# A change to a kernel

A Trainium2 kernel in raw Bass. Each change is traced through the code before it is run; then its result is given, and at the end why.

## The inputs

From the reference program:

~~~python
kernel_name = 'mk_audio_tower_d2_tok_audfeat1024_r4_d2a8c1'
~~~

The reference program's inputs, by name, type and shape:

~~~text
x: float32 [8, 750, 128]
L0_tok_W: float32 [256, 256]
L0_tok_b: float32 [256]
L0_tok_gamma: float32 [256]
L0_tok_beta: float32 [256]
L0_attn_Wq: float32 [256, 1024]
L0_attn_Wk: float32 [256, 1024]
L0_attn_Wv: float32 [256, 1024]
L0_attn_Wo: float32 [1024, 256]
L0_attn_bo: float32 [256]
L0_ffn_router_w: float32 [256, 4]
L0_ffn_router_b: float32 [4]
L0_ffn_w1: float32 [4, 256, 1024]
L0_ffn_w3: float32 [4, 256, 1024]
L0_ffn_w2: float32 [4, 1024, 256]
L1_attn_phazor_real: float32 [256]
L1_attn_phazor_imag: float32 [256]
L1_attn_phazor_init_real: float32 [256]
L1_attn_phazor_init_imag: float32 [256]
L1_attn_last_conv_real: float32 [256]
L1_attn_last_conv_imag: float32 [256]
L1_ffn_w_gate: float32 [768, 256]
L1_ffn_w_up: float32 [768, 256]
L1_ffn_w_down: float32 [256, 768]
~~~

## The kernel

This version passes the check below. Parts that the changes do not touch are left out, as marked.

~~~python
from contextlib import ExitStack
import numpy as np
import concourse.bass as bass
from concourse import mybir
from concourse.alu_op_type import AluOpType as ALU
F32 = mybir.dt.float32
F32R = mybir.dt.float32r
BF16 = mybir.dt.bfloat16
ACT = mybir.ActivationFunctionType
AX_X = mybir.AxisListType.X
AX_XY = mybir.AxisListType.XY
P = 128
# ... lines 13 to 17 left out
DIM = 256
# ... lines 19 to 32 left out
def scopes(nc, made=None):
    ctx = ExitStack()
    sb = lambda name, shape, dt=F32: ctx.enter_context(nc.sbuf_tensor(name, shape, dt))
    def sem(name):
        s = ctx.enter_context(nc.semaphore(name))
        if made is not None:
            made.append(s)
        return s
    return ctx, sb, sem
# ... lines 42 to 53 left out
        sb("before", [P, P], BF16), sb("ones_b", [P, P], BF16), sb("slot_base", [P, EXPERTS]))}
def tokens_in(nc, psum, a, consts, ident, vec, decay, first, weights, h0_rows, x_dram, tables, cos, made):
    ctx, sb, sem = scopes(nc, made)
    with ctx:
# ... lines 58 to 76 left out
        loaded = [sem(f"tok_loaded{b}") for b in range(BATCH)]
        arrived = [sem(f"{n}_arrived") for n in matrices]
        stored = [sem(f"tok_stored{u}") for u in range(3)]
        x_stored = [sem(f"tok_x_stored{u}") for u in range(2)]
        summed, std_made, rstd_made = ([sem(f"tok_{n}{i}") for i in range(2)] for n in ("summed", "std_made", "rstd_made"))
        (w_in, rows_in, tok_made, y_made, h_scaled, h_gained, h_made, x_made, x_turned, x_high, x_kept, w_high, w_low_dve,
         w_low_pool, step, decayed, rooted, prepared, cleared, tables_in) = (
            sem(f"tok_{n}") for n in
            "w_in rows_in tok_made y_made h_scaled h_gained h_made x_made x_turned x_high x_kept w_high w_low_dve "
            "w_low_pool step decayed rooted prepared cleared tables_in".split())
        SPLIT_FROM = 2
        x_parts, rows, bo = tables["x_parts"], tables["x_rows"], tables["attn_bo"]
        here = lambda b: 0 <= b < BATCH
        def kept_in(b, part):
            return x_parts[:, b, part, :, :] if b < 2 else xt[:, b % 2, part, :, :]
# ... lines 92 to 94 left out
        with nc.Block() as block:
            @block.sync
            def _(sp):
# ... lines 98 to 111 left out
                for i in range(BATCH + 4):
                    if here(i):
# ... lines 114 to 127 left out
            def _(pe):
# ... lines 129 to 150 left out
                for i in range(BATCH + 3):
                    if here(i):
                        tokens(i)
                    if here(i - 3):
                        turn(i - 3)
            @block.scalar
            def _(act):
# ... lines 158 to 196 left out
                act.wait_ge(cleared, 3)
                for i in range(BATCH + 3):
                    if here(i):
                        deviation(0, i)
                    if here(i - 2):
                        deviation(1, i - 2)
                    if here(i):
                        scale_tokens(i)
                    if here(i - 2):
                        scale_rows(i - 2)
                    if here(i - 3):
# ... lines 208 to 211 left out
            def _(dve):
# ... lines 213 to 217 left out
                def first_turns():
# ... lines 219 to 246 left out
                    for part, part_of in enumerate(("re", "im")):
                        last = dve.tensor_tensor(first[:, part, :], c[part_of], c["unit"], ALU.mult)
# ... lines 249 to 251 left out
                    dve.tensor_copy(tables["before"][:], tables["before_f"][:])
# ... lines 253 to 297 left out
                for i in range(BATCH + 4):
                    if here(i):
                        biased(i)
                        stat(0, i, y[:, i % 2, :, :])
                    if here(i - 4):
# ... lines 303 to 305 left out
                    if here(i - 2):
                        dve.wait_ge(h_made, i - 1)
                        stat(1, i - 2, h[:, (i - 2) % 3, :, :])
                    if here(i):
                        inverse(0, i, h_scaled)
                    if here(i - 2):
# ... lines 312 to 315 left out
            def _(pool):
# ... lines 317 to 328 left out
                for b in range(3):
                    pool.memset(h[:, b, 2, :], 0.0).then_inc(cleared, 1)
                pool.wait_ge(rows_in, 16)
                for i in range(BATCH + 1):
                    if here(i):
# ... lines 334 to 360 left out
SPLIT_JOBS = [(e, k) for e in range(EXPERTS) for k in range(len(KEPT_SPLIT))]
SPLIT_BATCHES = range(1, 1 + len(SPLIT_JOBS) // 2)
SHARED_COLS = 5 * TOK + 2 * (3 * P + TOK)
def attention(nc, psum, h0_rows, x_dram, weights, a, consts, ident, x_slots, h_rows, onehot, where, shared, raw_w, w_in,
              split_w, scattered, tables, made):
    ctx, sb, sem = scopes(nc, made)
    with ctx:
        T = TILES
        x, sin, bo, rows, mask, ident_b, w, bias, cm, ids, before, ones_b, base = (tables[n] for n in TABLES)
        wq, wk, wv = ([w.rearrange("p (c n) -> p c n", c=2) for w in weights[n]] for n in range(3))
        wo = [w.rearrange("p (c n) -> p c n", c=PAIRS) for w in weights[3]]
        v = [sb(f"v_{part}", [P, TILES, PAIRS, 3 * HEAD], F32R) for part in ("high", "low")]
        qk = [sb(f"qk_{part}", [P, 2, 2, TOK], F32R) for part in ("high", "low")]
        raw, swapped = (shared[:, 2 * TOK * i:2 * TOK * (i + 1)].rearrange("p (u n) -> p u n", u=2) for i in range(2))
        rotated = sb("rotated", [P, AHEAD_ROWS, TOK])
        cos = shared[:, 4 * TOK:5 * TOK]
        neg_max = sb("neg_max", [P, 2, 4])
        row_sum = sb("row_sum", [P, 2, 4])
        inv_sum = sb("inv_sum", [P, 2, 2, TILES])
        inv_wide = sb("inv_wide", [P, 2, TILES, P])
        inv_rows = sb("inv_rows", [P, TOK])
        PROBS_AT = [0, P, 3 * P]
        probs = shared[:, 5 * TOK:SHARED_COLS].rearrange("p (u n) -> p u n", u=2)
        pt = [sb(f"pt_{part}", [P, 2, 2, TOK], F32R) for part in ("high", "low")]
        o = [sb(f"o_{part}", [P, PAIRS, TOK], F32R) for part in ("high", "low")]
        whole = sb("whole_w", [P, CHUNK_COLS])
        parts = [x[:].rearrange("p u k n -> p (u k n)")[:, 0:CHUNK_COLS] for x in pt]
        resid = sb("resid", [P, T, DIM])
        h = sb("attn_h", [P, T, DIM])
        xt = sb("router_x", [P, 2, TOK])
        holder = sb("holder", [P, 2 * PAIRS])
        stats = sb("row_stats", [P, T, 6])
        moments = sb("row_moments", [P, T, 2])
        std = sb("row_std", [P, T])
        warm = sb("exp_warm", [P, 1])
        rstd = sb("row_rstd", [P, T])
        shift = sb("row_shift", [P, T])
        odds = sb("odds", [P, 2, T, EXPERTS])
        top = sb("odds_top", [P, T])
        gt = sb("odds_gt", [P, T, EXPERTS, EXPERTS])
        eq = sb("odds_eq", [P, T, EXPERTS, EXPERTS])
        rank = sb("rank", [P, T, EXPERTS])
        chosen = sb("chosen", [P, 2, T, EXPERTS], BF16)
        total = sb("odds_total", [P, T])
        slot = sb("slot", [P, T, EXPERTS])
        slot_sum = sb("slot_sum", [P, T])
        slots = sb("slots", [P, 2, 2, T])
        slots_u = sb("slots_u", [P, 2, 2, T], mybir.dt.uint32)
        fill = sb("fill", [P, EXPERTS, CAPACITY // TILE_SLOTS])
        count = sb("tile_count", [P, EXPERTS])
        upto = sb("upto", [P, EXPERTS, EXPERTS])
        ends = sb("tile_ends", [P, EXPERTS])
        past = resid[:, 0, 0:EXPERT_TILES * EXPERTS].rearrange("p (t e) -> p t e", e=EXPERTS)
        place = resid[:, 1, 0:2 * EXPERT_TILES].rearrange("p (k t) -> p k t", k=2)
        owner = resid[:, 1, 2 * EXPERT_TILES:3 * EXPERT_TILES]
        start_of = resid[:, 1, 3 * EXPERT_TILES:4 * EXPERT_TILES]
        slots_cleared = sem("slots_cleared")
        whole_in, parts_high, parts_low, parts_stored = (sem(f"split_w_{n}") for n in ("in", "high", "low", "stored"))
        (summed, std_made, rstd_made, x_made, x_turned, xt_kept, logits_made, odds_read, shifted, odds_made,
         chosen_made, prefix_made, prefix_read, gates_made, slots_made, bo_added, table_made, step_made, h_stored) = (
            sem(f"route_{n}") for n in
            "summed std_made rstd_made x_made x_turned xt_kept logits_made odds_read shifted odds_made "
            "chosen_made prefix_made prefix_read gates_made slots_made bo_added table_made step_made h_stored".split())
        x_loaded = [sem(f"attn_x_loaded{u}") for u in range(2)]
        (resid_in, cleared, v_made, v_high, v_low, proj_made,
         proj_read, swap_made, rope_made, rot_made, qk_high, qk_ready, scores_made, max_made, exp_made,
         inv_made, inv_spread, inv_kept, o_scaled, turned, pt_high, pt_ready, mixed, o_high, o_ready, out_made, out_kept) = (
            sem(n) for n in
            "resid_in cleared v_made v_high v_low proj_made "
            "proj_read swap_made rope_made rot_made qk_high qk_ready scores_made max_made exp_made "
            "inv_made inv_spread inv_kept o_scaled turned pt_high pt_ready mixed o_high o_ready out_made out_kept".split())
        CR_READ, CR_ROT, CR_SCORES, CR_EXP, CR_TURN, CR_PT, CR_MIX, CR_O, CR_QK = 1, 2, 4, 1, 2, 1, 2, 1, 2
        CLEARED = 6
        BANK_PROJ, BANK_O, BANK_PT = 7, 6, 4
        LAST = BATCH - 1
        ROUTE_X, ROUTE_LOGITS, ROUTE_PREFIX = (3, 4), 5, 7
        SCATTER_AT = {5: ((0, 0), (0, 1)), 7: ((1, 0),), 9: ((1, 1),), 11: ((2, 0),), 13: ((2, 1),)}
        LEAD = 3
        TILE_ORDER = (2, 0, 1)
        VALUE_ORDER = (2, 0, 1)
        three = ((0, 0), (0, 1), (1, 0))
        swap = [i ^ 1 for i in range(32)]
        def score_bank(par, it):
            if it == 2:
                return psum[0:TILE_ROWS[2], 2 + par, 0:TOK]
            return psum[:, par, P * it:P * it + P * (it + 1)]
        def both_scores(it):
            if it == 2:
                return psum[0:TILE_ROWS[2], 2:4, 0:TOK]
            return psum[:, 0:2, P * it:P * it + P * (it + 1)]
        def probs_t(j):
            return (0, 0, TOK) if j == 0 else (1, 0, TOK - P) if j == 1 else (1, TOK - P, TOK - 2 * P)
        def turned_inverse(it):
            return psum[:, (BANK_PT, BANK_PT + 1, BANK_O)[it], TOK:TOK + TILE_ROWS[it]]
        def padded(part, t, half):
            rows = v[part][0:TILE_ROWS[t], t, 4 * half:4 * half + 4, :]
            return rows.rearrange("p c (k n) -> p c k n", k=3)[:, :, 0:3:2, :]
        def values_bank(t, half):
            return psum[0:TILE_ROWS[t], 2 * t + half, :].rearrange("p (c k n) -> p c k n", c=4, k=2)
        def out_bank(b, t):
            at = ((0, 1, 2) if b == LAST else (6, 7, 6))[t]
            return psum[0:TILE_ROWS[t], at, 0:DIM]
        def turned_bank(b, c):
            return psum[:, (4 + c) if b == LAST else BANK_PROJ, 0:TOK]
        def logits(b):
            return psum[:, 3 if b == LAST else BANK_PROJ, 0:T * EXPERTS].rearrange("p (t e) -> p t e", e=EXPERTS)
        def prefix(b):
            return psum[:, BANK_O if b == LAST else BANK_PROJ, 0:(T + 1) * EXPERTS].rearrange("p (t e) -> p t e", e=EXPERTS)
        const = lambda name: moe_const(cm, name)
        with nc.Block(no_gpsimd_drain=True) as block:
            @block.sync
            def _(sp):
                def load_whole(j):
                    e, k = SPLIT_JOBS[j]
                    if j:
                        sp.wait_ge(parts_low, j)
                    sp.dma_start(whole[:], a["experts"][e, KEPT_SPLIT[k], :, :]).then_inc(whole_in, 16)
                def store_parts(j):
                    e, k = SPLIT_JOBS[j]
                    sp.wait_ge(parts_low, j + 1)
                    for part in range(2):
                        sp.dma_start(split_w[e, k, :, part, :], parts[part].bitcast(F32)).then_inc(parts_stored, 16)
                for b in range(BATCH + 1):
                    if b == 1:
                        load_whole(0)
                    if b in SPLIT_BATCHES:
                        store_parts(2 * b - 2)
                        load_whole(2 * b - 1)
                        store_parts(2 * b - 1)
# ... lines 490 to 501 left out
                    if b == 0:
                        sp.dma_start(h_rows[TOKENS:TOKENS + TILE_SLOTS, :],
                                     a["c_slots"][0:TILE_SLOTS, 0:DIM]).then_inc(slots_cleared, 16)
                        for e in range(EXPERTS):
                            sp.dma_start(x_slots[e * CAPACITY:(e + 1) * CAPACITY, :],
                                         a["c_slots"]).then_inc(slots_cleared, 16)
# ... lines 508 to 517 left out
                sp.wait_ge(slots_cleared, 16 * (EXPERTS + 1))
                sp.wait_ge(h_stored, 32 * BATCH)
            @block.tensor
            def _(pe):
# ... lines 522 to 524 left out
                pe.wait_ge(cleared, CLEARED)
# ... lines 526 to 542 left out
                        pe.wait_ge(prefix_read, b - 1)
                    if 2 * LEAD <= n and b:
                        seventh_read(pe, b, (n - 1) // 2 - LEAD)
                    wqk = (wq, wk)[k]
                    for i, (hw, hx) in enumerate(three):
                        for half in range(2):
                            last = pe.matmul(psum[:, BANK_PROJ, 0:TOK], wqk[hw][:, half, P * c:P * (c + 1)],
                                             x[:, m % 2, hx, half, :], start=(i == half == 0),
                                             stop=(i == 2 and half == 1))
                    last.then_inc(proj_made, 1)
                def scores(b, c):
                    pe.wait_ge(exp_made, 16 * b + 2 * c + CR_EXP)
                    for it in range(TILES):
                        ni = TILE_ROWS[it]
                        for half in range(2):
                            for par in range(2):
                                r = slice(HEAD * par, HEAD * (par + 1))
                                pe.matmul(score_bank(par, it)[:, P * it:P * it + ni], ident_b[r, half, 0:ni],
                                          mask[r, half, 0:ni], start=(it != 1 and half == 0), stop=False,
                                          skip_group_check=True)
                    pe.wait_ge(qk_ready, 16 * b + 2 * c + 2 + CR_QK)
                    for it in TILE_ORDER:
                        ni = TILE_ROWS[it]
                        nj = P * it + ni
                        for i, (hq, hk) in enumerate(three):
                            for par in range(2):
                                r = slice(HEAD * par, HEAD * (par + 1))
                                last = pe.matmul(score_bank(par, it), qk[hq][r, c % 2, 0, P * it:P * it + ni],
                                                 qk[hk][r, c % 2, 1, 0:nj], start=False, stop=(i == 2),
                                                 skip_group_check=True)
                        if it != 0:
                            last.then_inc(scores_made, 1)
                def turn(b, h):
                    pe.wait_ge(exp_made, 16 * b + h + 1 + CR_EXP)
                    pe.wait_ge(pt_ready, 16 * b + h + CR_PT)
                    if h % 2 == 0 and 16 * b + h:
                        pe.wait_ge(inv_kept, 2 * (8 * b + h // 2) - 1)
                    for j in range(TILES):
                        bank, col, _ = probs_t(j)
                        for it in range(j, TILES):
                            ni, nj = TILE_ROWS[it], TILE_ROWS[j]
                            at, src = col + P * (it - j), PROBS_AT[it] + P * j
                            last = pe.transpose(psum[0:nj, BANK_PT + bank, at:at + ni],
                                                probs[0:ni, h % 2, src:src + nj], ident[0:ni, 0:ni])
                    if h % 2:
                        pe.wait_ge(inv_spread, 8 * b + h // 2 + 1)
                        last = turn_inverse(b, h // 2, (0, 1))
                    last.then_inc(turned, 1)
                def turn_inverse(b, c, tiles):
                    for it in tiles:
                        ni = TILE_ROWS[it]
                        last = pe.transpose(turned_inverse(it), inv_wide[0:ni, c % 2, it, :], ident[0:ni, 0:ni])
                    return last
                def mix(b, h):
                    c, par = h // 2, h % 2
                    pe.wait_ge(pt_ready, 16 * b + h + 1 + CR_PT)
                    if par == 0:
                        pe.wait_ge(o_ready, 8 * b + c + CR_O)
                        if c == 0 and b:
                            pe.wait_ge(out_kept, T * b)
                        turn_inverse(b, c, (2,))
                    for j in range(TILES):
                        bank, col, n = probs_t(j)
                        nj = TILE_ROWS[j]
                        for i, (hv, hp) in enumerate(three):
                            last = pe.matmul(psum[:, BANK_O, P * j:TOK],
                                             v[hv][0:nj, j, c, HEAD * par:HEAD * par + P],
                                             pt[hp][0:nj, par, bank, col:col + n],
                                             start=(par == i == j == 0),
                                             stop=(par == 1 and i == 2 and j == TILES - 1))
                    last.then_inc(mixed, 1)
                def values(b, tiles):
                    for t in tiles:
                        for half in range(2):
                            for i, (hw, hx) in enumerate(three):
                                for c in range(2):
                                    last = pe.matmul(psum[0:TILE_ROWS[t], 2 * t + half, :],
                                                     x[:, b % 2, hx, c, P * t:P * t + TILE_ROWS[t]],
                                                     wv[hw][:, c, BANK * half:BANK * (half + 1)],
                                                     start=(i == c == 0), stop=(i == 2 and c == 1))
                            last.then_inc(v_made, 1)
                def output(b, t, pairs=range(PAIRS)):
                    n = TILE_ROWS[t]
                    for i, (hw, ho) in enumerate(three):
                        for c in pairs:
                            last = pe.matmul(out_bank(b, t), o[ho][:, c, P * t:P * t + n], wo[hw][:, c, :],
                                             start=(i == c == 0), stop=(i == 2 and c == PAIRS - 1),
                                             skip_group_check=True)
                    if pairs[-1] == PAIRS - 1:
                        last.then_inc(out_made, 1)
                def turn_rows(b, c):
                    pe.wait_ge(x_made, T * (b + 1))
                    for k in range(T):
                        n = TILE_ROWS[k]
                        last = pe.transpose(turned_bank(b, c)[:, P * k:P * k + n], rows[0:n, b % 2, k, P * c:P * (c + 1)],
                                            ident[0:n, 0:n])
                    last.then_inc(x_turned, 1)
                def logit(b):
                    pe.wait_ge(xt_kept, 2 * (b + 1))
                    for k in range(T):
                        n = TILE_ROWS[k]
                        for c in range(2):
                            last = pe.matmul(logits(b)[0:n, k, :], xt[:, c, P * k:P * k + n], w[:, c, :],
                                             start=(c == 0), stop=(c == 1))
                    last.then_inc(logits_made, 1)
                def ahead_of(b):
                    pe.wait_ge(chosen_made, b + 1)
                    for k in range(T + 1):
                        some = range(min(k + 1, T))
                        for j in some:
                            n = TILE_ROWS[j]
                            m = TILE_ROWS[k] if k < T else P
# ... lines 655 to 728 left out
            def _(act):
# ... lines 730 to 817 left out
                    turned_high(b, 2 * c + 1)
                    if more or c + 1 < PAIRS:
                        exps(b, 2 * c + 2, (0, 1))
                        exps(b, 2 * c + 3, TILE_ORDER)
                    if more or ahead <= 2 * PAIRS:
                        qk_split(b, ahead - 1)
                    if projects:
                        qk_split(b, ahead)
                    if c + 1 == PAIRS:
                        out_high(b, c)
                    if b and c == ROUTE_LOGITS:
                        odds_exp(b - 1)
                act.wait_ge(cleared, CLEARED)
                for n in range(2 * LEAD):
                    if n % 2 == 0:
                        raw_copy(0, n)
                    if 0 < n < 2 * LEAD - 1:
                        qk_split(0, n - 1)
                exps(0, 0, TILE_ORDER)
                exps(0, 1, TILE_ORDER)
                qk_split(0, 2 * LEAD - 2)
                for b in range(BATCH):
                    begin(b)
                    for c in range(PAIRS):
                        step(b, c, b < LAST)
                deviation(LAST)
                scale_rows(LAST, range(T))
                keep_turned(LAST, 0)
                keep_turned(LAST, 1)
                odds_exp(LAST)
            @block.gpsimd
            def _(pool):
                pool.sem_inc(rot_made, CR_ROT)
                pool.sem_inc(qk_ready, CR_QK)
                def qk_split(b, n):
                    c, k = n // 2 % 2, n % 2
                    pool.wait_ge(qk_high, 16 * b + n + 1)
                    pool.tensor_tensor(qk[1][:, c % 2, k, :], rotated[:, n % AHEAD_ROWS, :],
                                       qk[0][:, c % 2, k, :].bitcast(F32), ALU.subtract).then_inc(qk_ready, 1)
                def split_part(j):
                    pool.wait_ge(parts_high, j + 1)
                    pool.tensor_tensor(parts[1], whole[:], parts[0].bitcast(F32), ALU.subtract).then_inc(parts_low, 1)
                def scatter(b, pieces):
                    u = b % 2
                    if b == 0:
                        pool.wait_ge(slots_cleared, 16 * (EXPERTS + 1))
                    pool.wait_ge(slots_made, b + 1)
                    pool.wait_ge(gates_made, b + 1)
                    pool.wait_ge(x_made, T * (b + 1))
                    for k, j in pieces:
                        n = TILE_ROWS[k]
                        pool.indirect_dma_start(
                            x_slots, bass.IndirectOffsetOnAxis(ap=slots_u[0:n, u, j, k:k + 1], axis=0),
                            rows[0:n, u, k, :], None).then_inc(scattered[u], 16)
                for part in range(2):
                    pool.memset(v[part].rearrange("p t c (k n) -> p (t c) k n", k=3)[:, :, 1, :].bitcast(F32), 0.0).then_inc(cleared, 1)
                for b in range(BATCH):
                    for n in range(2 * PAIRS):
                        k, m = n % AHEAD_ROWS, 16 * b + n
                        if n % 2 == 0:
                            pool.wait_ge(proj_read, m + 1 + CR_READ)
                            pool.wait_ge(qk_ready, m - 1 + CR_QK)
                            pool.tensor_tensor(rotated[:, k, :], raw[:, n // 2 % 2, :], cos[:], ALU.mult).then_inc(rope_made, 1)
                        pool.wait_ge(swap_made, m + 1)
                        pool.tensor_tensor(swapped[:, n % 2, :], swapped[:, n % 2, :], sin[:], ALU.mult).then_inc(rope_made, 1)
                        if n % 2:
                            pool.wait_ge(proj_read, m + 1 + CR_READ)
                        pool.wait_ge(rope_made, m + 1 + m // 2 + 1)
                        pool.tensor_tensor(rotated[:, k, :], rotated[:, k, :], swapped[:, n % 2, :],
                                           ALU.add).then_inc(rot_made, 1)
                        if n or b:
                            qk_split(b, n - 1)
                        if n == 2 * LEAD - 1 and b in SPLIT_BATCHES:
                            split_part(2 * b - 2)
                            split_part(2 * b - 1)
                        if b >= 2 and n in SCATTER_AT:
                            scatter(b - 2, SCATTER_AT[n])
                qk_split(LAST, 2 * PAIRS - 1)
                for b in (LAST - 1, LAST):
                    scatter(b, [(k, j) for k in range(T) for j in range(2)])
                for u in range(2):
                    pool.wait_ge(scattered[u], 16 * T * BATCH)
            @block.vector
            def _(dve):
                dve.sem_inc(pt_ready, CR_PT)
                dve.sem_inc(o_ready, CR_O)
                dve.memset(row_sum[:], 1.0).then_inc(cleared, 1)
                dve.memset(psum[:, BANK_PT:BANK_PT + 2, 0:TOK], 0.0).then_inc(cleared, 1)
                dve.memset(neg_max[:], 0.0).then_inc(cleared, 1)
                dve.memset(moments[:], 1.0).then_inc(cleared, 1)
                dve.wait_ge(cleared, CLEARED)
                def swap_pairs(b, n):
                    m, k = 16 * b + n, n % AHEAD_ROWS
                    if n % 2 == 0:
                        dve.wait_ge(proj_read, m + 1 + CR_READ)
                        dve.memset(holder[:, n % (2 * PAIRS):n % (2 * PAIRS) + 1], 0.0)
                        dve.stream_shuffle(swapped[:, 0, :], raw[:, n // 2 % 2, :], swap).then_inc(swap_made, 1)
                        return
                    dve.wait_ge(proj_made, m + 1)
                    if m >= 2:
                        dve.wait_ge(rot_made, m - 1 + CR_ROT)
                    if m >= AHEAD_ROWS:
                        dve.wait_ge(qk_ready, m - AHEAD_ROWS + 1 + CR_QK)
                    dve.memset(holder[:, n % (2 * PAIRS):n % (2 * PAIRS) + 1], 0.0)
                    dve.stream_shuffle(swapped[:, 1, :], psum[:, BANK_PROJ, 0:TOK], swap).then_inc(swap_made, 1)
                    dve.tensor_tensor(rotated[:, k, :], psum[:, BANK_PROJ, 0:TOK], cos[:], ALU.mult).then_inc(proj_read, 1)
                def maxima(b, c):
                    for it in TILE_ORDER:
                        ni = TILE_ROWS[it]
                        if it != 1:
                            dve.wait_ge(scores_made, 16 * b + 2 * c + (1 if it == 2 else 2) + CR_SCORES)
# ... lines 929 to 1119 left out
def expert_tiles(nc, psum, a, x_slots, h_rows, onehot, where, raw, w_in, split_w, added, ident, vec, first, turn, feed, up_gate, down,
                 spent, made):
    ctx, sb, sem = scopes(nc, made)
    with ctx:
        RAW, RING = RAW_CHUNKS, CHUNKS
        xin = sb("slot_rows", [P, 2, BLOCKS, ROW])
        xt = [sb(f"slots_{part}", [P, 2, 2, TILE_SLOTS], F32R) for part in ("high", "low")]
        both = sb("expert_w", [P, RING, 2, CHUNK_COLS], F32R)
        w = [both[:, :, part, :] for part in range(2)]
        silu = sb("silu", [P, 2, TILE_SLOTS])
        act_f = sb("expert_act", [P, 2, TILE_SLOTS])
        act_hl = [sb(f"expert_act_{part}", [P, 2, TILE_SLOTS], F32R) for part in ("high", "low")]
# ... lines 1132 to 1139 left out
        wq_in = [sem(f"q_w_in{m}") for m in range(3)]
        wq_step, wq_made, wq_turned, wq_high, wq_low = (
            sem(f"q_w_{n}") for n in ("step", "made", "turned", "high", "low"))
# ... lines 1143 to 1156 left out
        def group_dst(n, part):
            dst = groups[n][2][part]
            return dst if len(dst.shape) == 3 else dst.rearrange("p (k n) -> p k n", k=GROUP)
        split_in = [sem(f"expert_split_in{k}") for k in range(len(KEPT_SPLIT))]
# ... lines 1161 to 1165 left out
        x_in = [sem(f"slots_in{u}") for u in range(2)]
        (w_high, w_low, x_turned, x_high, x_low, up_made, silu_made, act_made, high_made, low_made, down_made, y_kept,
         picked_made, gate_made, ids_kept, doubled) = (
            sem(f"expert_{n}") for n in
# ... lines 1170 to 1172 left out
        with nc.Block(no_gpsimd_drain=True) as block:
# ... lines 1174 to 1321 left out
            def _(dve):
# ... lines 1323 to 1369 left out
                def double_turns(s, h):
                    n = 2 ** s
                    k = min(n, TOK - n)
                    for part in range(2):
                        last = dve.tensor_scalar(turn_tmp[:, part, 0:k], turn[:, 1 - part, h, 0:k],
                                                 turn[:, 1, h, n - 1:n], None, ALU.mult)
                    follow(last)
                    for part, op in ((0, ALU.subtract), (1, ALU.add)):
                        last = dve.scalar_tensor_tensor(turn[:, part, h, n:n + k], turn[:, part, h, 0:k],
                                                        turn[:, 0, h, n - 1:n], turn_tmp[:, part, 0:k], ALU.mult, op)
                    follow(last)
                def feeds(h):
                    pr, pi = vec["L1_attn_phazor_init_real"], vec["L1_attn_phazor_init_imag"]
                    for part, start in enumerate((pi, pr)):
                        last = dve.tensor_scalar(turn_tmp[:, part, :], turn[:, 1, h, :], start[:, h:h + 1], None, ALU.mult)
                    follow(last)
                    for part, (start, op) in enumerate(((pr, ALU.add), (pi, ALU.subtract))):
                        last = dve.scalar_tensor_tensor(feed[:, part, h, :], turn[:, 0, h, :], start[:, h:h + 1],
                                                        turn_tmp[:, part, :], ALU.mult, op)
# ... lines 1389 to 1453 left out
def recurrence(nc, psum, norm, peaks, h_rows, late_rows, consts, ident, vec, decay, turn, feed, spent, made):
    ctx, sb, sem = scopes(nc, made)
    with ctx:
        T = TILES
        h = sb("late_h", [P, BATCH, T, DIM])
# ... lines 1459 to 1467 left out
        joined = sb("joined", [P, 2, T, DIM])
# ... lines 1469 to 1475 left out
        h_in = [sem(f"rec_h_in{b}") for b in range(BATCH)]
        stored = [sem(f"rec_stored{u}") for u in range(2)]
        (summed, std_made, rstd_made, x_made, x_turned, fed_re, fed_im, scanned, turned_back, join_made, join_kept,
         summed2, std2_made, rstd2_made, y_made, y_turned, norm_kept, peak_made, step, prepared) = (
            sem(f"rec_{n}") for n in
# ... lines 1481 to 1483 left out
        here = lambda b: 0 <= b < BATCH
        def join_bank(b, k):
            return psum[0:TILE_ROWS[k], BANK_J + 2 * (b % 2) + k // 2, DIM * (k % 2):DIM * (k % 2) + DIM]
        with nc.Block() as block:
            @block.sync
            def _(sp):
# ... lines 1490 to 1493 left out
                for b in range(BATCH):
                    sp.wait_ge(join_kept, T * (b + 1))
                    many, few = token_rows(late_rows, b)
                    sp.dma_start(many, joined[:, b % 2, 0:2, :]).then_inc(stored[b % 2], 16)
                    sp.dma_start(few, joined[0:TILE_ROWS[2], b % 2, 2, :]).then_inc(stored[b % 2], 16)
# ... lines 1499 to 1501 left out
            def _(pe):
# ... lines 1503 to 1513 left out
                def join(b):
# ... lines 1515 to 1518 left out
                    for k in range(T):
                        n, at = TILE_ROWS[k], join_bank(b, k)
                        for c in range(HALVES):
                            for part in range(2):
                                pe.matmul(at[:, P * c:P * (c + 1)], state[:, u, part, c, P * k:P * k + n],
                                          (ident, minus)[part][:], start=(c == part == 0), stop=False,
# ... lines 1525 to 1541 left out
                for i in range(BATCH + 2):
                    if here(i - 1):
                        join(i - 1)
                    if here(i - 2):
                        turn_y(i - 2)
                    if here(i + 2):
                        turn_x(i + 2)
            @block.scalar
            def _(act):
# ... lines 1551 to 1564 left out
                def keep_join(b):
                    if b >= 2:
                        act.wait_ge(stored[b % 2], 32 * (b // 2))
                    for k in range(T):
                        act.wait_ge(join_made, T * b + min(T, k // 2 * 2 + 2))
                        act.activation(joined[0:TILE_ROWS[k], b % 2, k, :], join_bank(b, k), ACT.Copy).then_inc(join_kept, 1)
# ... lines 1571 to 1574 left out
                def normalise2(b):
# ... lines 1576 to 1580 left out
                    for k in range(T):
                        n = TILE_ROWS[k]
                        last = act.activation(y[0:n, u, k, :], joined[0:n, u, k, :], ACT.Identity,
                                              scale=rstd2[0:n, u, k:k + 1], bias=shift2[0:n, u, k:k + 1])
                    last.then_inc(y_made, 1)
                def keep_norm(b):
                    act.wait_ge(y_turned, b + 1)
                    act.activation(norm[:, :, tokens_of(b)], psum[:, BANK_N:BANK_N + 2, 0:TOK], ACT.Copy).then_inc(norm_kept, 1)
                act.wait_ge(prepared, 1)
                for b in range(2):
                    deviation(b)
                    normalise(b)
                for i in range(BATCH + 2):
                    if here(i + 2):
                        deviation(i + 2)
                    if here(i - 2):
                        deviation2(i - 2)
                    if here(i + 2):
                        normalise(i + 2)
                    if here(i - 1):
                        keep_join(i - 1)
                    if here(i - 2):
                        normalise2(i - 2)
                        keep_norm(i - 2)
            @block.vector
            def _(dve):
                done = [0]
                def link(ins):
                    done[0] += 1
                    ins.then_inc(step, 1)
                    dve.wait_ge(step, done[0])
                def stat(b):
                    u = b % 2
                    dve.wait_ge(h_in[b], 32)
                    for k in range(T):
                        last = dve.bn_stats(stats[0:TILE_ROWS[k], u, k, :], h[0:TILE_ROWS[k], b, k, :])
                    link(last)
                    for k in range(T):
                        dve.bn_aggr(moments[0:TILE_ROWS[k], u, k, :], stats[0:TILE_ROWS[k], u, k, :]).then_inc(summed, 1)
                def inverse(b):
                    u = b % 2
                    dve.wait_ge(std_made, b + 1)
                    if b >= 2:
                        dve.wait_ge(x_made, b - 1)
                    link(dve.reciprocal(rstd[:, u, :], std[:, u, :]))
                    dve.scalar_tensor_tensor(shift[:, u, :], moments[:, u, :, 0], -1.0, rstd[:, u, :],
                                             ALU.mult, ALU.mult).then_inc(rstd_made, 1)
                def feeding(b, k):
                    u = b % 2
                    dve.wait_ge(x_turned, b + 1)
                    dve.tensor_tensor(fed[:, u, k, :, :], psum[:, BANK_X:BANK_X + 2, 0:TOK], feed[:, k, :, :],
                                      ALU.mult).then_inc((fed_re, fed_im)[k], 1)
                def scan(b, k):
                    u = b % 2
                    dve.wait_ge((fed_re, fed_im)[k], b + 1)
                    if b >= 2:
                        dve.wait_ge(join_made, T * (b - 1))
                    for c in range(HALVES):
                        last = dve.tensor_tensor_scan(state[:, u, k, c, :], decay[:, c:c + 1].broadcast_to((P, TOK)),
                                                      fed[:, u, k, c, :], lasts[k][:, c:c + 1], ALU.mult, ALU.add)
                    last.then_inc(scanned, 1)
                def stat2(b):
                    u = b % 2
                    dve.wait_ge(join_kept, T * (b + 1))
                    for k in range(T):
                        last = dve.bn_stats(stats2[0:TILE_ROWS[k], u, k, :], joined[0:TILE_ROWS[k], u, k, :])
                    link(last)
                    for k in range(T):
                        dve.bn_aggr(moments2[0:TILE_ROWS[k], u, k, :], stats2[0:TILE_ROWS[k], u, k, :]).then_inc(summed2, 1)
                def inverse2(b):
                    u = b % 2
                    dve.wait_ge(std2_made, b + 1)
                    if b >= 2:
                        dve.wait_ge(y_made, b - 1)
                    link(dve.reciprocal(rstd2[:, u, :], std2[:, u, :]))
                    dve.scalar_tensor_tensor(shift2[:, u, :], moments2[:, u, :, 0], -1.0, rstd2[:, u, :],
                                             ALU.mult, ALU.mult).then_inc(rstd2_made, 1)
                def peak(b):
                    u, n = b % 2, TILE_ROWS[2]
                    dve.wait_ge(y_made, b + 1)
                    dve.tensor_reduce(peaks[:, 2 * b:2 * b + 1], y[:, u, 0:2, :], AX_XY, ALU.max, apply_absolute_value=True)
                    dve.tensor_reduce(peaks[0:n, 2 * b + 1:2 * b + 2], y[0:n, u, 2, :], AX_X, ALU.max,
                                      apply_absolute_value=True).then_inc(peak_made, 1)
                dve.memset(moments[:], 1.0)
                dve.memset(moments2[:], 1.0)
                dve.memset(peaks, 0.0)
                link(dve.tensor_scalar(minus[:], ident[:], -1.0, None, ALU.mult))
                dve.sem_inc(prepared, 1)
                stat(0)
                inverse(0)
                stat(1)
                inverse(1)
                for k in range(2):
                    feeding(0, k)
                for i in range(BATCH + 3):
                    if here(i):
                        scan(i, 0)
                    if here(i + 2):
                        stat(i + 2)
                    if here(i - 2):
                        stat2(i - 2)
                    if here(i + 2):
                        inverse(i + 2)
                    if here(i):
                        scan(i, 1)
                    if here(i - 2):
                        inverse2(i - 2)
                    if here(i + 1):
                        for k in range(2):
                            feeding(i + 1, k)
                    if here(i - 3):
                        peak(i - 3)
            @block.gpsimd
            def _(pool):
                def turn_back(b, k):
                    u = b % 2
                    pool.wait_ge(scanned, 2 * b + k + 1)
                    pool.tensor_tensor(state[:, u, k, :, :], state[:, u, k, :, :], turn[:, k, :, :],
                                       ALU.mult).then_inc(turned_back, 1)
                for s in spent:
                    pool.sem_clear(s)
                for i in range(BATCH):
                    for k in range(2):
                        turn_back(i, k)
MAGIC = 1.5 * 2.0 ** 23
ACT_MAX = 32767.0
WEIGHT_MAX = 7.0
SIG_STEPS = 65536.0
SIG_MAGIC = MAGIC / SIG_STEPS
TINY = 1e-12
QCHUNKS = QFFN // P
QCOLS = QFFN * DIM // P
UPS = 3
GROUP = 3
BLOCKS_IN_GROUP = GROUP * P // QBLOCK
def weight_groups(up_gate, down):
    groups = []
    for m in range(2):
        for c in range(HALVES):
            for g in range(0, QCHUNKS, GROUP):
                groups.append((m * QCOLS + g * DIM + c * P, DIM,
                               [up_gate[k][:, c, m * QFFN + g * P:m * QFFN + (g + GROUP) * P] for k in range(2)]))
    for m in range(HALVES):
        for g in range(0, QCHUNKS, GROUP):
            groups.append((2 * QCOLS + m * QFFN + g * P, P,
                           [down[k][:, g:g + GROUP, m * P:(m + 1) * P] for k in range(2)]))
    return groups
def quantised_ffn(nc, psum, norm, up, peaks_x, a, consts, ident, up_gate, down, late_rows, out):
    ctx, sb, sem = scopes(nc)
    up_dram = nc.dram_tensor("up_spill", [P, QCHUNKS, TOKENS], F32, kind="Internal").ap()
    three = ((0, 0), (0, 1), (1, 0))
    with ctx:
        half = lambda m: (slice(UNIT * (m % 2), UNIT * (m % 2) + UNIT), tokens_of(m // 2))
        WIDE = QCHUNKS * TOK
        UNIT, UNITS, RING = QCHUNKS // 2, 2 * BATCH, 4
        areas = [sb(f"q_tokens_{part}", [P, HALVES * TOKENS], F32R) for part in ("high", "low")]
        high, low = (x[:].rearrange("p (c n) -> p c n", c=HALVES) for x in areas)
        shared = sb("q_shared", [P, 2, QCHUNKS, TOK])
        sig = shared[:].rearrange("p u c n -> p (u c) n").rearrange("p (r c) n -> p r c n", r=RING)
        q = shared[:, :, 0:HALVES, :]
        ints = shared[:].rearrange("p u c n -> p (u c n)").bitcast(mybir.dt.int16) \
            .rearrange("p (u c n) -> p u c n", u=RING, n=TOK)
# ... lines 1743 to 1747 left out
        peaks = sb("q_peaks", [P, 4, UNITS])
# ... lines 1749 to 1762 left out
        (own_made, own_turned, top_made, top_spread, steps_made, step, q_made, high_made, low_made, made, kept, peaked, ranged,
         gate_scaled, sig_made, sig_ready, prod_made, act_scaled, up_rounded, out_made,
         p_made, p_high, p_low, down_made, result_made, prepared) = (
            sem(f"q_{n}") for n in
# ... lines 1767 to 1769 left out
        up_out, up_in = ([sem(f"q_up_{n}{u}") for u in range(UPS)] for n in ("out", "in"))
        late_in, stored = ([sem(f"q_{n}{u}") for u in range(2)] for n in ("late_in", "stored"))
# ... lines 1772 to 1774 left out
        with nc.Block() as block:
# ... lines 1776 to 1917 left out
            def _(dve):
# ... lines 1919 to 1948 left out
                def peak_of(which, n, of):
                    dve.tensor_reduce(peaks[:, which, n:n + 1], of, AX_XY, ALU.max,
# ... lines 1951 to 1965 left out
                def act_peak(m):
                    c, t = half(m)
                    dve.wait_ge(prod_made, m + 1)
                    dve.tensor_reduce(peaks[:, ACT_, m:m + 1], gate[:, c, t], AX_XY, ALU.max,
# ... lines 1970 to 1975 left out
                def out_peak(k):
                    dve.wait_ge(out_made, k + 1)
                    dve.tensor_reduce(peaks[:, OUT_, k:k + 1], gate[:, :, tokens_of(order[k])], AX_XY, ALU.max,
# ... lines 1979 to 2009 left out
                measure(STEP_GATE, peaks[:, GATE_, 0:BATCH], S_GATE, I_GATE, (peaked, BATCH))
# ... lines 2011 to 2017 left out
                measure(STEP_UP, peaks[:, UP_, :], S_UP, I_UP, (peaked, BATCH + UNITS))
                act_peak(UNITS - 1)
                measure(STEP_ACT, peaks[:, ACT_, :], S_ACT, I_ACT, (ranged, UNITS), S_PROD)
# ... lines 2021 to 2024 left out
                measure(STEP_OUT, peaks[:, OUT_, 0:BATCH], S_OUT, I_OUT, (ranged, UNITS + BATCH), S_BOTH)
# ... lines 2026 to 2036 left out
def audio_tower(nc, a, out):
    with ExitStack() as ctx:
# ... lines 2039 to 2068 left out
        with ExitStack() as attn:
            matrices = ("L0_attn_Wq", "L0_attn_Wk", "L0_attn_Wv", "L0_attn_Wo")
            cols = DIM * INNER // P
            weights = [[attn.enter_context(nc.sbuf_tensor(f"{n}_{part}", [P, cols], F32R))[:]
                        for part in ("high", "low")] for n in matrices]
# ... lines 2074 to 2084 left out
        up_gate = [ctx.enter_context(nc.sbuf_tensor(f"up_gate_{part}", [P, HALVES, 2 * QFFN], F32R))
                   for part in ("high", "low")]
        down = [ctx.enter_context(nc.sbuf_tensor(f"down_{part}", [P, QCHUNKS, DIM], F32R))
                for part in ("high", "low")]
# ... lines 2089 to 2120 left out
    before = np.triu(np.ones((P, P), np.float32), 1)
# ... lines 2122 to 2154 left out
~~~

## The check

Each version is built for the chip and then run in the instruction-level simulator with its race detector on. The run must end, and the outputs must be finite and agree with the reference within bounds. A version can fail by a data race, a semaphore race, a deadlock, NaN or inf, wrong values, a read of memory that it has not written, or a refusal by the build. The simulator fills memory that was never written with NaN and refuses most reads of bytes that still belong to an earlier tile.

## Change 1, to the kernel above

~~~diff
--- before.py
+++ after.py
@@ -1663,6 +1663,7 @@
                                       apply_absolute_value=True).then_inc(peak_made, 1)
                 dve.memset(moments[:], 1.0)
                 dve.memset(moments2[:], 1.0)
+                dve.tensor_tensor_reduce(joined[:, 0, 0:2, :], h[:, 0, 0:2, :], h[:, 1, 0:2, :], 1.0, 0.0, ALU.mult, ALU.max, peaks[:, 0:1])
                 dve.memset(peaks, 0.0)
                 link(dve.tensor_scalar(minus[:], ident[:], -1.0, None, ALU.mult))
                 dve.sem_inc(prepared, 1)
~~~

### Trace

1. The diff has one hunk, in the vector program of `recurrence`, between `dve.memset(moments2[:], 1.0)` and `dve.memset(peaks, 0.0)`. It adds one `tensor_tensor_reduce`. The instruction reads `h[:, 0, 0:2, :]` and `h[:, 1, 0:2, :]`, and writes `joined[:, 0, 0:2, :]` and `peaks[:, 0:1]`. It has no wait and no increment, and touches no PSUM.

2. Shapes. `h` is `[P, BATCH, T, DIM]`, so each input slice is [128, 2, 256], 512 fp32 per partition. `joined` is `[P, 2, T, DIM]`, so `joined[:, 0, 0:2, :]` is also [128, 2, 256]. `peaks[:, 0:1]` is [128, 1]. The indices 0 and 1 of `h` need BATCH of at least 2, and the surrounding loops and `for b in range(2)` on the scalar engine assume that. All operands are SBUF, start at partition 0 and are fp32. Both tensor inputs therefore start in the same quadrant, and the two-quadrant hang of the Vector engine does not arise. No new buffer is allocated, so space is unchanged.

3. Could the build refuse it? The operands are two tensors, two immediates, two ALU ops and a [P, 1] accumulator output. Nothing in the printed lines contradicts that form. The Trainium skill does not say more about this instruction, so a refusal remains only a small possibility.

4. Who writes `h`, and when? `h = sb("late_h", ...)` is created in this function, with `h_in = [sem(f"rec_h_in{b}") ...]` for its loads. The loads themselves are in left-out sync lines 1490 to 1493. The printed reader shows the protocol: `stat(b)` does `dve.wait_ge(h_in[b], 32)` before `bn_stats(..., h[0:TILE_ROWS[k], b, k, :])`. That is two transfers of 16 per batch. Scratch name `late_h` has no other printed writer.

5. What has the vector engine waited for when the new line issues? In this block its program is: definitions, memset `moments`, memset `moments2`, the new line. The first `wait_ge` is inside the later `link`, on `step` 1. The first wait on `h_in[0]` is in `stat(0)` and the first on `h_in[1]` in `stat(1)`; both follow the added line. At issue, `h_in[0]` and `h_in[1]` may be 0. The block's entry cannot help, because the loads are issued inside the block by the sync engine.

6. Is there an indirect order? The later wait on `h_in[0]` >= 32 orders the later `bn_stats` after the load, but says nothing about an earlier read. In the other direction, a load would need to wait for the read. The added instruction carries no increment, and the only later signals before `stat(0)` are `step` and `prepared`. The printed user of `prepared` is `act.wait_ge(prepared, 1)`. A load held on `prepared` is not suggested by any printed line. The DMA page of the Trainium skill ("DMA: Bandwidth & Descriptors") says the landed data is known only from the full completion count. Hence the DMA writes of `h[:, 0]` and `h[:, 1]` and this vector read are unordered: a data race on the same bytes.

7. What does the read return if it runs first? Either bytes left by earlier scopes at that address or never-written NaN. The address cannot be formed from the printed lines, so a NaN or unwritten-read report is possible. The conflict of step 6 exists whichever bytes are there.

8. The write of `joined[:, 0, 0:2, :]`. The next writer is `keep_join(0)` on the scalar engine, after `act.wait_ge(prepared, 1)`. `prepared` is raised after `link(dve.tensor_scalar(...))` has waited for a later vector instruction's completion, in a strictly FIFO queue. Its readers `stat2` and the stores wait for `join_kept`. This write is overwritten in order and harmless.

9. The write of `peaks[:, 0:1]` is followed at once by `dve.memset(peaks, 0.0)` on the same engine, with no wait between. The vector page describes a pipeline flush between such instructions and warns only about read after write. Column 0 is then rewritten by `peak(0)`. Final values are thus unaffected, unless the detector flags this pair too, which would be the same class.

10. Weighing: outputs would likely survive, since both destinations are rewritten. The read of `h` ahead of `h_in` is unordered on every schedule and ranks first; an unwritten or NaN read depends on leftover memory and comes second. The forecast is a data race on `late_h` between the sync engine's loads and the added vector instruction.

Verdict before the run: it fails with a data race (chance of passing: 4 in 100).

### Result

The version read memory that it had not written, or went out of bounds.

~~~text
RuntimeError: Attempt to read data for sbuf tensor late_h (id: 131) accessed memory that's potentially conflicting with
  - slot_rows (line 35, 
~~~

## Trying a fix

Steps 5 and 7 found it: the added line reads `late_h` batches 0 and 1 before `h_in[0]` and `h_in[1]` reach 32. The message's `late_h` (id 131) is that input; `slot_rows` (line 35) is the earlier buffer overlapping it. The message is cut there.

~~~diff
--- before.py
+++ after.py
@@ -1664,5 +1664,7 @@
                 dve.memset(moments[:], 1.0)
                 dve.memset(moments2[:], 1.0)
-                dve.tensor_tensor_reduce(joined[:, 0, 0:2, :], h[:, 0, 0:2, :], h[:, 1, 0:2, :], 1.0, 0.0, ALU.mult, ALU.max, peaks[:, 0:1])
+                for b in range(2):
+                    dve.wait_ge(h_in[b], 32)
+                link(dve.tensor_tensor_reduce(joined[:, 0, 0:2, :], h[:, 0, 0:2, :], h[:, 1, 0:2, :], 1.0, 0.0, ALU.mult, ALU.max, peaks[:, 0:1]))
                 dve.memset(peaks, 0.0)
                 link(dve.tensor_scalar(minus[:], ident[:], -1.0, None, ALU.mult))
~~~

Both loads have landed before the read, with the same count of 32 that `stat` uses. `link` also completes the write of `peaks[:, 0:1]` before the memset, and its `done` count stays matched with `step`. The new risk is a deadlock, should a left-out load wait for `prepared`; that is unlikely, since each batch of `h` has its own slot. No space is added, and both destinations are rewritten later. Chance of passing: 88 in 100.

The patched version passed the check.

The run confirms that the waits close the refused read and that no deadlock follows, a point the forecast had to guess from left-out loads; the patched version was not run on a chip. The patch cures the fault and keeps the whole instruction. It gives up an overlap: the `peaks` memset, `minus` and `prepared`, and so the scalar program behind `prepared`, now wait for both loads. No run tested `link` without the waits, or the waits without `link`.

## Why change 1 failed

The rule that decides the case is stated in the check: most reads of bytes that still belong to an earlier tile are refused. It needs no second access, only a read ahead of the first write that claims the bytes. Before the change, `dve.wait_ge(h_in[b], 32)` in `stat(b)` protected the vector engine's reads of `h`.

On a chip the read would take old or half-landed bytes. By the code the results go nowhere: `dve.memset(peaks, 0.0)` clears column 0, and `keep_join(0)` rewrites the slice of `joined` after `prepared`. Whether the unwaited overwrite of `peaks` always lands last is not settled, and no chip run is given.

The trace in hindsight. The forecast was wrong in class, though steps 4 to 6 reached the cause. The error lies in steps 7 and 10. Step 7 called such a report only possible, since "The address cannot be formed from the printed lines", and step 10 ranked an unordered pair above it "on every schedule". No address was needed. `late_h` is new in this scope, and no printed line writes it. By the `h_in` protocol its first writers are the loads in the left-out sync lines, while only two memsets stand before the read. Whatever its address, its bytes at that point are either never written or an earlier tensor's, and the check refuses both. The race was real by the code, but the read came before the writes it would have raced with.

The pipeline flush and the read-after-write warning in step 9 give no rule for the order of the two writes to `peaks`. Its conclusion that the final values are unaffected does not need that order, because `peak(0)` rewrites column 0 after its wait on `y_made`, which the scalar engine raises only after `prepared`. The patched version puts a wait between the two writes through `link`, so its pass does not settle the order of the two unwaited writes.

To carry over. When an added instruction reads a freshly allocated tensor before the first wait on its load, and runs ahead of the load itself, forecast the read of unwritten or earlier-tensor bytes ahead of the race, because the checker meets the read before the write it would have raced with.
